# A change to a kernel

A Trainium2 kernel in Tile for eight cores. Each change is traced through the code before it is run; then its result is given, and at the end why.

## The inputs

From the reference program:

~~~python
kernel_name = 'mk_vit_tower_cls_d1_tok_img1024_r4_31c033'
~~~

The reference program's inputs, by name, type and shape, before any split over the cores:

~~~text
x: bfloat16 [64, 3, 96, 96]
cls_tok: bfloat16 [1, 1, 256]
L0_tok_W: bfloat16 [256, 768]
L0_tok_b: bfloat16 [256]
L0_tok_pos_embd: bfloat16 [1, 36, 256]
L0_attn_Wq: bfloat16 [256, 256]
L0_attn_Wk: bfloat16 [256, 256]
L0_attn_Wv: bfloat16 [256, 256]
L0_attn_Wo: bfloat16 [256, 256]
L0_ffn_gate_w: bfloat16 [16, 256]
L0_ffn_gate_bias: bfloat16 [16]
L0_ffn_w1: bfloat16 [16, 128, 256]
L0_ffn_w2: bfloat16 [16, 256, 128]
L0_ffn_w3: bfloat16 [16, 128, 256]
L0_ffn_ws1: bfloat16 [128, 256]
L0_ffn_ws2: bfloat16 [256, 128]
L0_ffn_ws3: bfloat16 [128, 256]
~~~

## The kernel

This version passes the check below.

~~~python
from contextlib import ExitStack
from concourse import bass, mybir
from concourse.replica_groups import get_cc_xor_peer_info
BF = mybir.dt.bfloat16
F32 = mybir.dt.float32
ALU = mybir.AluOpType
ACTF = mybir.ActivationFunctionType
AX = mybir.AxisListType
ET = mybir.EngineType
TILES = [(0, 3), (3, 3), (6, 2)]
ROWS = [(0, 40), (40, 128), (168, 128)]
BIG = 1.0e30
def input_shard_spec():
    e = ("core_a", "core_b", "hbm")
    return {
        "x": (e, None, None, None),
        "L0_ffn_w1": (e, None, None),
        "L0_ffn_w2": (e, None, None),
        "L0_ffn_w3": (e, None, None),
    }
def kernel(tc, ins, outs):
    nc = tc.nc
    ins = {k: v[tuple(slice(None) for _ in v.shape)] for k, v in ins.items()}
    out = outs[0][:, :, :]
    x = ins["x"]
    PE, V, S, G = nc.tensor, nc.vector, nc.scalar, nc.gpsimd
    with ExitStack() as ctx:
        const = ctx.enter_context(tc.tile_pool(name="const", bufs=1))
        work = ctx.enter_context(tc.tile_pool(name="work", bufs=2))
        small = ctx.enter_context(tc.tile_pool(name="small", bufs=6))
        hpool = ctx.enter_context(tc.tile_pool(name="hp", bufs=17))
        dpool = ctx.enter_context(tc.tile_pool(name="dram", bufs=1, space=bass.MemoryType.DRAM))
        psh = ctx.enter_context(tc.psum_pool(name="psh", bufs=1))
        psb = ctx.enter_context(tc.psum_pool(name="psb", bufs=1))
        turns, order = [0], [0, 1, 2, 3, 4]
        def ps(shape, dt=F32, bank=None):
            if bank is None:
                bank = order[turns[0] % 5]
                turns[0] += 1
            return psb.tile(shape, dt, name=f"b{bank}", tag=f"b{bank}")
        def f32(t):
            names = "abcde"[:len(t.shape) - 1]
            return t.rearrange(f"p {' '.join(names)} -> p ({' '.join(names)})").bitcast(F32)
        xs = const.tile([96, 3, 768], BF, name="xs")
        W_sb = const.tile([128, 2, 768], BF, name="W_sb")
        Wt_ = ins["L0_tok_W"].rearrange("(a p) d -> p a d", p=128)
        def load_x(c):
            nc.sync.dma_start(out=xs[:, c, :], in_=x[:, c].rearrange("b (r h) w -> b r (h w)", h=8))
        def load_W(k0, k1):
            nc.sync.dma_start(out=W_sb[:, :, k0 * 128:k1 * 128], in_=Wt_[:, :, k0 * 128:k1 * 128])
        load_x(0)
        load_x(1)
        load_W(0, 2)
        load_x(2)
        load_W(2, 4)
        load_W(4, 6)
        w13 = const.tile([128, 2, 2, 256], BF, name="w13")
        w2n = const.tile([128, 2, 2, 128], BF, name="w2n")
        nc.sync.dma_start(out=w13[:, 0], in_=ins["L0_ffn_w1"].rearrange("e i d -> i e d"))
        nc.sync.dma_start(out=w13[:, 1], in_=ins["L0_ffn_w3"].rearrange("e i d -> i e d"))
        nc.sync.dma_start(out=w2n[:], in_=ins["L0_ffn_w2"].rearrange("e (a p) i -> p e a i", p=128))
        wz = const.tile([128, 256], BF, name="wz")
        V.memset(wz[:], 0.0)
        zt = const.tile([128, 1], F32, name="zt")
        V.memset(zt[:], 0.0)
        posb = const.tile([128, 256], BF, name="posb")
        V.memset(posb[:], 0.0)
        nc.sync.dma_start(out=posb[0:1, :], in_=ins["cls_tok"][0])
        nc.sync.dma_start(out=posb[1:37, :], in_=ins["L0_tok_pos_embd"][0])
        nc.sync.dma_start(out=posb[37:38, :], in_=ins["L0_tok_b"].unsqueeze(0))
        Wq = const.tile([128, 2, 256], BF, name="Wq")
        Wk = const.tile([128, 2, 256], BF, name="Wk")
        Wv = const.tile([128, 2, 256], BF, name="Wv")
        Wo = const.tile([128, 2, 256], BF, name="Wo")
        for t, n in ((Wk, "Wk"), (Wq, "Wq"), (Wv, "Wv"), (Wo, "Wo")):
            nc.sync.dma_start(out=t[:], in_=ins["L0_attn_" + n].rearrange("(a p) d -> p a d", p=128))
        gw = const.tile([16, 256], BF, name="gw")
        nc.sync.dma_start(out=gw[:], in_=ins["L0_ffn_gate_w"])
        gbias = const.tile([128, 16], BF, name="gbias")
        nc.sync.dma_start(out=gbias[:], in_=ins["L0_ffn_gate_bias"].partition_broadcast(128))
        ws13 = const.tile([128, 2, 256], BF, name="ws13")
        ws2 = const.tile([128, 2, 128], BF, name="ws2")
        nc.sync.dma_start(out=ws13[:, 0], in_=ins["L0_ffn_ws1"])
        nc.sync.dma_start(out=ws13[:, 1], in_=ins["L0_ffn_ws3"])
        ident = const.tile([128, 128], BF, name="ident")
        G.memset(f32(ident[:]), 0.0)
        G.affine_select(out=ident[:], in_=ident[:], compare_op=ALU.not_equal, fill=1.0,
                        base=0, pattern=[[-1, 128]], channel_multiplier=1)
        nident = const.tile([128, 128], BF, name="nident")
        G.memset(f32(nident[:]), 0.0)
        G.affine_select(out=nident[:], in_=nident[:], compare_op=ALU.not_equal, fill=-1.0,
                        base=0, pattern=[[-1, 128]], channel_multiplier=1)
        sel_t = const.tile([128, 296], BF, name="sel")
        G.memset(sel_t[:].bitcast(F32), 0.0)
        sel = sel_t[:].rearrange("p (b n) -> p b n", n=37)
        G.affine_select(out=sel, in_=sel, compare_op=ALU.not_equal, fill=1.0,
                        base=-37, pattern=[[0, 8], [0, 37]], channel_multiplier=1)
        G.memset(sel[:, :, 0:1], 0.0)
        for r in (0, 64):
            G.affine_select(out=sel, in_=sel, compare_op=ALU.not_equal, fill=1.0,
                            base=-r, pattern=[[0, 8], [-1, 37]], channel_multiplier=1)
        patchT = const.tile([128, 6, 8, 37], BF, name="patchT")
        G.memset(patchT[:, :, :, 0:1], 0.0)
        mhalf = const.tile([128, 1], F32, name="mhalf")
        G.memset(mhalf[:], -0.5)
        hm = const.tile([128, 8], F32, name="hm")
        G.memset(hm[:], 1.0)
        G.affine_select(out=hm[:], in_=hm[:], compare_op=ALU.is_ge, fill=0.0,
                        base=0, pattern=[[-16, 8]], channel_multiplier=1)
        G.affine_select(out=hm[:], in_=hm[:], compare_op=ALU.is_ge, fill=0.0,
                        base=15, pattern=[[16, 8]], channel_multiplier=-1)
        hm4 = const.tile([128, 4], F32, name="hm4")
        G.tensor_tensor(out=hm4[:], in0=hm[:, 0:4], in1=hm[:, 4:8], op=ALU.add)
        cmask = const.tile([128, 37], BF, name="cmask")
        G.memset(cmask[:], 0.0)
        for r in (0, 64):
            G.affine_select(out=cmask[r:r + 64], in_=cmask[r:r + 64], compare_op=ALU.is_ge, fill=-BIG,
                            base=0, pattern=[[-1, 37]], channel_multiplier=1)
        pexp = []
        for T in range(3):
            t = const.tile([111, 18, 37], BF, name=f"pexp{T}")
            G.memset(t[:, 16:18, :], 0.0)
            pexp.append(t)
        qz = const.tile([128, 2, 8 * 148], BF, name="qz")
        V.memset(qz[:], 0.0)
        ptz = [const.tile([111, 6, 462], BF, name=f"ptz{T}") for T in range(3)]
        for T in range(2):
            S.copy(out=ptz[T][:, :, :350].bitcast(F32), in_=zt[:111].unsqueeze(2).broadcast_to([111, 6, 175]))
        vexp_t = const.tile([111, 8 * 306], BF, name="vexp")
        vexp = vexp_t[:].rearrange("p (b r g d) -> p b r g d", b=8, r=3, g=6)
        vsb = const.tile([128, 3, 3, 6, 17], BF, name="vsb")
        vdram = dpool.tile([296, 3, 6, 17], BF, name="vdram")
        gb05 = const.tile([128, 16], F32, name="gb05")
        comb = const.tile([128, 160], BF, name="comb")
        G.memset(comb[:, 48:160], 0.0)
        yts = const.tile([128, 2, 128], BF, name="yts")
        G.memset(yts[:], 0.0)
        mv2 = const.tile([128, 2, 2], F32, name="mv2")
        rs2 = const.tile([128, 2], F32, name="rs2")
        gs8 = const.tile([128, 3, 8], F32, name="gs8")
        ob = const.tile([128, 3, 256], BF, name="ob")
        oall = const.tile([128, 3, 7, 256], BF, name="oall")
        G.memset(ptz[2][:, :, :240].bitcast(F32), 0.0)
        G.memset(vexp_t[:].bitcast(F32), 0.0)
        G.memset(vsb[:, :, :, 5, 0:16], 0.0)
        G.memset(vsb[:, :, :, :, 16], 1.0)
        G.memset(gs8[:], -BIG)
        def filler(n, rhs, K, bank=None):
            if n:
                fill = ps([128, 256], F32, bank)
                for _ in range(n):
                    PE.matmul(fill[:], lhsT=wz[:K, 0:128], rhs=rhs, start=True, stop=True, skip_group_check=True)
        filler(11, wz[:], 128)
        xsv = xs[:].rearrange("p j (ph wp pw) -> p j wp ph pw", ph=8, wp=6)
        xg = const.tile([96, 3, 6, 8, 16], BF, name="xg")
        for j in range(3):
            V.tensor_copy(out=xg[:, j], in_=xsv[:, j])
        pT4 = patchT[:].rearrange("p (c u) b n -> p c u b n", u=2)
        pTf = patchT[:].rearrange("p k b n -> p k (b n)")
        sel_f = sel_t[:]
        WT = const.tile([128, 6, 2, 128], BF, name="WT")
        WTf = WT[:].rearrange("p k a e -> p k (a e)")
        gT = const.tile([128, 2, 16], BF, name="gT")
        wmine = const.tile([128, 2, 6, 128], BF, name="wmine")
        h_ps, spare = [], []
        with tc.manual_schedule(engines={ET.PE, ET.Activation, ET.DVE}):
            Vc, Sc = V.tensor_copy, S.copy
            def patches(c, *parts):
                n = 6 // len(parts)
                for i, (bank, copy) in enumerate(parts):
                    p = ps([128, n, 8, 6, 2], BF, bank)
                    pf = p[:].rearrange("p w b h u -> p w (b h u)")
                    for w in range(n):
                        PE.transpose(pf[:, w], xg[:, c, i * n + w].rearrange("p a b -> p (a b)"), ident[0:96, 0:96])
                    dst = pT4[:, c, :, :, 1:37].rearrange("p u b (h w) -> p w b h u", w=6)
                    copy(out=dst[:, i * n:(i + 1) * n], in_=p[:])
            def weights(c, bank, copy):
                p = ps([128, 2, 2, 128], BF, bank)
                for k in range(2):
                    for a in range(2):
                        PE.transpose(p[:, k, a, :], W_sb[:, a, (2 * c + k) * 128:(2 * c + k + 1) * 128], ident[:])
                copy(out=WT[:, 2 * c:2 * c + 2], in_=p[:])
            patches(0, (0, Sc))
            filler(1, wz[:], 128, 4)
            patches(1, (1, Sc))
            weights(0, 4, Vc)
            patches(2, (2, Sc), (3, Sc))
            weights(1, 0, Vc)
            weights(2, 1, Vc)
            def own_weights(e, p, lo, hi):
                for k in range(lo, hi):
                    m, a = divmod(k, 2)
                    PE.transpose(p[:, k], w13[:, m, e, a * 128:(a + 1) * 128] if m < 2 else w2n[:, e, a, :], ident[:])
            own0 = ps([128, 6, 128], BF, 4)
            for T in range(3):
                t = psh.tile([128, 512], F32, name=f"h{T}", tag=f"h{T}")
                h_ps.append(t[:, 0:256])
                spare.append(t[:, 256:512])
            def embed(T, lo, hi):
                t0 = ROWS[T][0]
                for k in range(lo, hi):
                    PE.matmul(h_ps[T], lhsT=pTf[:, k, t0:t0 + 128], rhs=WTf[:, k, :], start=(k == 0), stop=False)
                if hi == 6:
                    PE.matmul(h_ps[T], lhsT=sel_f[:, t0:t0 + 128], rhs=posb[:], start=False, stop=True)
            embed(0, 0, 2)
            own_weights(0, own0, 0, 4)
            embed(0, 2, 4)
            embed(1, 0, 2)
            embed(0, 4, 6)
            own_weights(0, own0, 4, 6)
            S.copy(out=wmine[:, 0], in_=own0[:])
            embed(1, 2, 6)
            embed(2, 0, 6)
            p = ps([128, 2, 16], BF, 3)
            for a in range(2):
                PE.transpose(p[:, a], gw[:, a * 128:(a + 1) * 128], ident[:16, :16])
            S.copy(out=gT[:], in_=p[:])
            own1 = ps([128, 6, 128], BF, 2)
            own_weights(1, own1, 0, 6)
            filler(3, WT[:, 0].rearrange("p a e -> p (a e)"), 128)
        walls = [const.tile([128, 8, 768], BF, name=f"wall{e}") for e in range(2)]
        def broadcast(e):
            with tc.collective(replica_groups=[list(range(8))], shared_outs=[walls[e][:]], sems=1) as cc:
                inc = cc.remote_dma_broadcast_einops(walls[e][:], wmine[:, e].rearrange("p s i -> p (s i)"),
                                                     remote_sem=cc.sems[0], repeat="R p f -> S p R f")
                cc.wait_inc(cc.sems[0], inc, acquire=[walls[e][:]])
        broadcast(0)
        xnT = const.tile([128, 2, 296], BF, name="xnT")
        x2T = const.tile([128, 2, 296], BF, name="x2T")
        kT = const.tile([128, 2, 296], BF, name="kT")
        oT = const.tile([128, 2, 296], BF, name="oT")
        kexp = const.tile([128, 2, 4, 296], BF, name="kexp")
        sts, mvs, rss, nbs, xcs, xns = {}, {}, {}, {}, {}, {}
        sps, mxs, qps, os_, rcs, ons = {}, {}, {}, {}, {}, {}
        def span(T):
            b0, ni = TILES[T]
            return b0, ni, ni * 37, b0 * 37
        def rows(T):
            return ROWS[T]
        def stats(T):
            stats_a(T)
            stats_b(T)
        def stats_a(T):
            P = 128
            st = small.tile([128, 6], F32, name="st")
            V.bn_stats(out=st[:P], in_=h_ps[T][:P, :])
            sts[T] = st
        def stats_b(T):
            stats_c(T)
            stats_d(T)
        def stats_c(T):
            P, st = 128, sts[T]
            mv = small.tile([128, 2], F32, name="mv")
            V.bn_aggr(out=mv[:P], in_=st[:P])
            mvs[T] = mv
        def stats_d(T):
            P, mv = 128, mvs[T]
            rs = small.tile([128, 1], F32, name="rs")
            V.tensor_scalar(out=mv[:P, 1:2], in0=mv[:P, 1:2], scalar1=1e-5, scalar2=None, op0=ALU.add)
            G.tensor_tensor(out=rs[:P], in0=mv[:P, 1:2], in1=mhalf[:P], op=ALU.pow)
            rss[T] = rs
        def negmean(T, eng=V):
            P = 128
            nb = small.tile([128, 1], F32, name="nb")
            eng.tensor_scalar(out=nb[:P], in0=mvs[T][:P, 0:1], scalar1=rss[T][:P], scalar2=-1.0, op0=ALU.mult, op1=ALU.mult)
            nbs[T] = nb
        def norm(T, act=False):
            P = 128
            xn = work.tile([128, 256], BF, name="xn", bufs=3)
            if act:
                S.activation(out=xn[:P], in_=h_ps[T][:P, :], func=ACTF.Identity, scale=rss[T][:P], bias=nbs[T][:P])
            else:
                V.tensor_scalar(out=xn[:P], in0=h_ps[T][:P, :], scalar1=mvs[T][:P, 0:1], scalar2=rss[T][:P],
                                op0=ALU.subtract, op1=ALU.mult)
            xns[T] = xn
        def center(T, act=False):
            P = 128
            xc = work.tile([128, 256], F32, name="xc", bufs=2)
            if act:
                nb = small.tile([128, 1], F32, name="nb")
                V.tensor_scalar(out=nb[:P], in0=mvs[T][:P, 0:1], scalar1=-1.0, scalar2=None, op0=ALU.mult)
                S.activation(out=xc[:P], in_=h_ps[T][:P, :], func=ACTF.Identity, bias=nb[:P])
            else:
                V.tensor_scalar(out=xc[:P], in0=h_ps[T][:P, :], scalar1=mvs[T][:P, 0:1], scalar2=None, op0=ALU.subtract)
            xcs[T] = xc
        def unit(T, act=False):
            P = 128
            xn = work.tile([128, 256], BF, name="xn", bufs=3)
            if act:
                S.mul(out=xn[:P], in_=xcs[T][:P], mul=rss[T][:P])
            else:
                V.tensor_scalar(out=xn[:P], in0=xcs[T][:P], scalar1=rss[T][:P], scalar2=None, op0=ALU.mult)
            xns[T] = xn
        def turn(T, dst, copy, bank):
            t0, P = rows(T)
            p = ps([128, 2, 128], BF, bank)
            for a in range(2):
                PE.transpose(p[:, a, :], xns[T][:, a * 128:(a + 1) * 128], ident[:])
            copy(out=dst[:, :, t0:t0 + P], in_=p[:, :, :P])
        VALUES = [(0, 128, 0), (128, 128, 0), (192, 104, 64)]
        def values(i, bank):
            t0, n, lo = VALUES[i]
            p = ps([128, 256], F32, bank)
            for a in range(2):
                PE.matmul(p[:n], lhsT=xnT[:, a, t0:t0 + n], rhs=Wv[:, a, :], start=(a == 0), stop=(a == 1))
            return p
        def values_out(i, p, copy):
            t0, n, lo = VALUES[i]
            copy(out=vsb[lo:n, i, :, 0:5, 0:16], in_=p[lo:n, 0:240].rearrange("p (g r d) -> p r g d", r=3, d=16))
            copy(out=vsb[lo:n, i, 0, 5, 0:16], in_=p[lo:n, 240:256])
            return nc.sync.dma_start(out=vdram[t0 + lo:t0 + n], in_=vsb[lo:n, i])
        def spread_values(lo, hi):
            for r in range(3):
                nc.sync.dma_start(out=vexp[r * 37:(r + 1) * 37, lo:hi, r].rearrange("k b g d -> k b (g d)"),
                                  in_=vdram[lo * 37:hi * 37, r].rearrange("(b k) g d -> k b (g d)", k=37))
        def projection(W, c, bank):
            p = ps([128, 296], F32, bank)
            for a in range(2):
                PE.matmul(p[:], lhsT=W[:, a, c * 128:(c + 1) * 128], rhs=xnT[:, a, :], start=(a == 0), stop=(a == 1))
            return p
        def mask_keys(c, ms):
            for m in ms:
                V.tensor_scalar(out=kexp[:, c, m, :], in0=kT[:, c, :], scalar1=hm4[:, m:m + 1], scalar2=None, op0=ALU.mult)
        def mask_keys_pool(c, m):
            G.tensor_tensor(out=kexp[:, c, m, :], in0=kT[:, c, :], in1=hm4[:, m:m + 1].broadcast_to([128, 296]), op=ALU.mult)
        def spread_queries(c):
            S.mul(out=qz[:, c].rearrange("p (b s) -> p b s", s=148)[:, :, :37],
                  in_=qps[c][:].rearrange("p (b t) -> p b t", t=37), mul=0.25)
        def scores(T, j, bank):
            b0, ni, P, t0 = span(T)
            if bank is None:
                parts = [(c, c + 1, spare[c][:111, 0:148].rearrange("p (c m k) -> p c m k", c=1, k=37)) for c in range(2)]
            else:
                parts = [(0, 2, ps([111, 2, 4, 37], F32, bank)[:])]
            for lo, hi, s in parts:
                PE.matmul(s[:P].rearrange("p c m k -> p (c m k)"), lhsT=sel_t[64 * j:64 * j + 64, t0:t0 + P],
                          rhs=cmask[64 * j:64 * j + 64].unsqueeze(1).broadcast_to([64, 4 * (hi - lo), 37]),
                          start=bank is not None, stop=True, skip_group_check=True)
            sps[T, j] = parts
        def scores_of(T, j, c):
            b0, ni, P, t0 = span(T)
            s = next(s[:P, c - lo] for lo, hi, s in sps[T, j] if lo <= c < hi)
            for i in range(ni):
                b = b0 + i
                PE.matmul(s.rearrange("p m k -> p (m k)"),
                          lhsT=qz[64 * j:64 * j + 64, c, b * 148 - 37 * i:b * 148 - 37 * i + P],
                          rhs=kexp[64 * j:64 * j + 64, c, :, b * 37:(b + 1) * 37],
                          start=False, stop=True, skip_group_check=True)
        def maxima(T, j):
            P = span(T)[2]
            mx = small.tile([111, 8], BF, name="mx")
            for lo, hi, s in sps[T, j]:
                V.tensor_reduce(out=mx[:P, 4 * lo:4 * hi], in_=s[:P].rearrange("p c m k -> p (c m) k"), axis=AX.X, op=ALU.max)
            mxs[T, j] = mx
        def shift(T, j):
            P = span(T)[2]
            for lo, hi, s in sps[T, j]:
                PE.matmul(s[:P].rearrange("p c m k -> p (c m k)"), lhsT=nident[:P, :P],
                          rhs=mxs[T, j][:P, 4 * lo:4 * hi].unsqueeze(2).broadcast_to([P, 4 * (hi - lo), 37]),
                          start=False, stop=True, skip_group_check=True)
        def exps(T, j):
            P = span(T)[2]
            for lo, hi, s in sps[T, j]:
                S.activation(out=pexp[T][:P, 0:16].rearrange("p (c j m) k -> p c j m k", j=2, m=4)[:, lo:hi, j],
                             in_=s[:P], func=ACTF.Exp)
        def probsT(T, *copies):
            P, ni = span(T)[2], span(T)[1]
            pef = pexp[T][:].rearrange("p h k -> p (h k)")
            dst = ptz[T][:, :, :148 * ni].rearrange("p g (i s) -> p g i s", s=148)[:, :, :, :37]
            n = 6 // len(copies)
            for j, (bank, copy) in enumerate(copies):
                pt = ps([111, n, 112], BF, bank)
                for g in range(n):
                    PE.transpose(pt[:, g, :P], pef[:P, (j * n + g) * 111:(j * n + g + 1) * 111], ident[:P, :P])
                copy(out=dst[:, j * n:(j + 1) * n], in_=pt[:, :, 0:P].rearrange("p g (i t) -> p g i t", t=37))
        def attend(T, bank):
            b0, ni, P, t0 = span(T)
            o = ps([128, 18, 17], F32, bank)
            of = o[:].rearrange("p h d -> p (h d)")
            for g in range(6):
                for i in range(ni):
                    PE.matmul(of[:, g * 51:g * 51 + 51], lhsT=ptz[T][:, g, i * 111:i * 111 + 128],
                              rhs=vexp[:, b0 + i, :, g, :],
                              start=(i == 0), stop=(i == ni - 1))
            os_[T] = o
        def recip(T):
            P, o = span(T)[2], os_[T]
            rc = small.tile([111, 16], F32, name="rc")
            V.reciprocal(out=rc[:P], in_=o[:P, 0:16, 16])
            rcs[T] = rc
        def scale(T):
            P, o, rc = span(T)[2], os_[T], rcs[T]
            on = work.tile([111, 16, 16], BF, name="on", bufs=3)
            V.tensor_tensor(out=on[:P], in0=o[:P, 0:16, 0:16], in1=rc[:P].unsqueeze(2).broadcast_to([P, 16, 16]), op=ALU.mult)
            ons[T] = on
        def oturn(T, copy, bank):
            P, t0 = span(T)[2:]
            onf = ons[T][:].rearrange("p h d -> p (h d)")
            p = ps([128, 2, 112], BF, bank)
            for a in range(2):
                PE.transpose(p[:, a, :P], onf[:P, a * 128:(a + 1) * 128], ident[:P, :P])
            copy(out=oT[:, :, t0:t0 + P], in_=p[:, :, :P])
        def project(T):
            t0, P = rows(T)
            for a in range(2):
                PE.matmul(h_ps[T][:P], lhsT=oT[:, a, t0:t0 + P], rhs=Wo[:, a, :], start=False, stop=(a == 1), skip_group_check=True)
        wsT = const.tile([128, 6, 128], BF, name="wsT")
        def shared_weights(bank):
            p = ps([128, 6, 128], BF, bank)
            for s_ in range(6):
                m, a = divmod(s_, 2)
                PE.transpose(p[:, s_], ws13[:, m, a * 128:(a + 1) * 128] if m < 2 else ws2[:, a, :], ident[:])
            return p
        def gate_logits(T):
            t0, P = rows(T)
            for a in range(2):
                PE.matmul(lg[:, T, :], lhsT=x2T[:, a, t0:t0 + 128], rhs=gT[:, a, :], start=(a == 0), stop=(a == 1))
        Vc, Sc = V.tensor_copy, S.copy
        with tc.manual_schedule(engines={ET.PE, ET.Activation, ET.DVE, ET.Pool}):
            stats(0)
            stats(1)
            negmean(0)
            stats(2)
            norm(0, act=True)
            center(2, act=True)
            norm(1)
            turn(0, xnT, Sc, 0)
            G.tensor_scalar(out=gb05[:], in0=gbias[:], scalar1=0.5, scalar2=None, op0=ALU.add)
            S.copy(out=wmine[:, 1, 0:3], in_=own1[:, 0:3])
            filler(2, xns[0][:], 128, 3)
            unit(2)
            turn(1, xnT, Sc, 1)
            t0, P = rows(2)
            for a, bank, copy in ((0, 0, Sc), (1, 3, Vc)):
                p = ps([128, 128], BF, bank)
                PE.transpose(p[:, :P], xns[2][:P, a * 128:(a + 1) * 128], ident[:P, :P])
                copy(out=xnT[:, a, t0:t0 + P], in_=p[:, :P])
            S.copy(out=wmine[:, 1, 3:6], in_=own1[:, 3:6])
            sent = values_out(0, values(0, 4), Vc)
            with tc.issue_after(sent.ins):
                nc.sync.dma_start(out=ws2[:], in_=ins["L0_ffn_ws2"].rearrange("(a p) i -> p a i", p=128))
            kp = [projection(Wk, 0, 3)]
            S.copy(out=kT[:, 0, :], in_=kp[0][:])
            values_out(1, values(1, 1), Sc)
            kp.append(projection(Wk, 1, 0))
            S.copy(out=kT[:, 1, :], in_=kp[1][:])
            mask_keys(0, (0, 1))
            mask_keys_pool(0, 3)
            mask_keys_pool(1, 2)
            values_out(2, values(2, 2), Vc)
            mask_keys(0, (2,))
            qps[0] = projection(Wq, 0, 4)
            spread_queries(0)
            mask_keys(1, (0, 1, 3))
            qps[1] = projection(Wq, 1, 3)
            spread_queries(1)
            spread_values(0, 3)
            spread_values(3, 8)
            scores(0, 0, 1)
            scores(0, 1, 0)
            scores_of(0, 0, 0)
            scores_of(0, 1, 0)
            scores(1, 0, 4)
            scores(1, 1, 2)
            scores(2, 0, 3)
            scores(2, 1, None)
            scores_of(0, 0, 1)
            maxima(0, 0)
            scores_of(0, 1, 1)
            maxima(0, 1)
            for j in range(2):
                scores_of(1, j, 0)
                scores_of(1, j, 1)
                maxima(1, j)
            for j in range(2):
                scores_of(2, j, 0)
                scores_of(2, j, 1)
                maxima(2, j)
            for j in range(2):
                shift(0, j)
                exps(0, j)
            gate0 = small.tile([111, 1], BF, name="gate0")
            G.tensor_copy(out=gate0[:74], in_=mxs[2, 1][:74, 0:1])
            broadcast(1)
            for j in range(2):
                shift(1, j)
                exps(1, j)
            probsT(0, (1, Vc))
            for j in range(2):
                shift(2, j)
                exps(2, j)
            probsT(1, (4, Vc))
            attend(0, 0)
            recip(0)
            probsT(2, (3, Sc), (1, Vc))
            attend(1, 2)
            scale(0)
            recip(1)
            attend(2, 4)
            oturn(0, Sc, 1)
            scale(1)
            recip(2)
            scale(2)
            oturn(1, Sc, 3)
            project(0)
            oturn(2, Sc, 0)
            tl = const.tile([1, 1], F32, name="tl")
            S.activation(out=tl[:], in_=pexp[2][0:1, 15, 0:1], func=ACTF.Silu)
            stats_a(0)
            stats_c(0)
            project(1)
            stats_a(1)
            stats_d(0)
            project(2)
            stats_a(2)
            for T in (1, 2):
                V.bn_aggr(out=mv2[:, T - 1], in_=sts[T][:])
                mvs[T], rss[T] = mv2[:, T - 1], rs2[:, T - 1:T]
            V.tensor_scalar(out=mv2[:, :, 1], in0=mv2[:, :, 1], scalar1=1e-5, scalar2=None, op0=ALU.add)
            G.tensor_tensor(out=rs2[:], in0=mv2[:, :, 1], in1=mhalf[:].broadcast_to([128, 2]), op=ALU.pow)
            center(1, act=True)
            center(2)
            norm(0)
            p = shared_weights(4)
            lg = ps([128, 3, 16], F32, 0)
            unit(2, act=True)
            unit(1)
            late = ons[2][:].rearrange("p h d -> p (h d)")[:74]
            filler(11, late, 74, 1)
            turn(0, x2T, Sc, 2)
            turn(1, x2T, Sc, 3)
            turn(2, x2T, Vc, 1)
            filler(2, late, 74, 2)
            gate_logits(0)
            gate_logits(1)
            gate_logits(2)
            V.tensor_copy(out=wsT[:, 0:3], in_=p[:, 0:3])
            V.tensor_copy(out=wsT[:, 3:6], in_=p[:, 3:6])
            N = 128
            th = const.tile([128, 3, 16], F32, name="th")
            S.activation(out=th[:N], in_=lg[:N], func=ACTF.Tanh, scale=0.5)
            sb = const.tile([128, 3, 4, 4], F32, name="sb")
            sbf = sb[:].rearrange("p t g e -> p t (g e)")
            V.scalar_tensor_tensor(out=sbf[:N], in0=th[:N], scalar=0.5, in1=gb05[:N].unsqueeze(1).broadcast_to([N, 3, 16]),
                                   op0=ALU.mult, op1=ALU.add)
            V.tensor_reduce(out=gs8[:N, :, 0:4], in_=sb[:N], axis=AX.X, op=ALU.max)
            m8 = const.tile([128, 3, 8], F32, name="m8")
            for T in range(3):
                V.max(out=m8[:N, T, :], in_=gs8[:N, T, :])
            V.memset(m8[:N, :, 2:8], -2 * BIG)
            gr = const.tile([128, 3, 8], F32, name="gr")
            for T in range(3):
                V.match_replace(out=gr[:N, T, :], in_to_replace=m8[:N, T, :], in_values=gs8[:N, T, :], imm_value=2 * BIG)
            pen = const.tile([128, 3, 4], F32, name="pen")
            V.tensor_scalar(out=pen[:N], in0=gr[:N, :, 0:4], scalar1=BIG, scalar2=-BIG, op0=ALU.is_lt, op1=ALU.mult)
            sm2 = const.tile([128, 3, 16], F32, name="sm2")
            V.tensor_tensor(out=sm2[:N].rearrange("p t (g e) -> p t g e", g=4), in0=sb[:N],
                            in1=pen[:N].unsqueeze(3).broadcast_to([N, 3, 4, 4]), op=ALU.add)
            n8 = const.tile([128, 3, 8], F32, name="n8")
            rep = const.tile([128, 3, 16], F32, name="rep")
            for T in range(3):
                V.max(out=n8[:N, T, :], in_=sm2[:N, T, :])
            V.memset(n8[:N, :, 4:8], -2 * BIG)
            for T in range(3):
                V.match_replace(out=rep[:N, T, :], in_to_replace=n8[:N, T, :], in_values=sm2[:N, T, :], imm_value=2 * BIG)
            sc = const.tile([128, 3, 16], F32, name="sc")
            sc_ins = G.tensor_scalar(out=sc[:N], in0=th[:N], scalar1=0.5, scalar2=0.5, op0=ALU.mult, op1=ALU.add)
            V.scalar_tensor_tensor(out=comb[:, 0:48].rearrange("p (t e) -> p t e", e=16), in0=rep[:N], scalar=BIG, in1=sc[:N], op0=ALU.is_gt, op1=ALU.mult)
            cT = const.tile([16, 296], BF, name="cT")
            cdram = dpool.tile([16, 296], BF, name="cdram")
            cball = const.tile([128, 16, 296], BF, name="cball")
            def spread_comb():
                p = ps([128, 296], BF)
                for T, (t0, P) in enumerate(ROWS):
                    PE.transpose(p[:, t0:t0 + 128], comb[:, T * 16:T * 16 + 128], ident[:])
                V.tensor_copy(out=cT[:], in_=p[:16])
                nc.sync.dma_start(out=cdram[:], in_=cT[:])
                pairs = cdram[:].rearrange("(r e) t -> e r t", e=2)
                for k in range(4):
                    nc.sync.dma_start(out=cball[:, k * 4:(k + 1) * 4, :],
                                      in_=pairs[k // 2, k % 2 * 4:k % 2 * 4 + 4].partition_broadcast(128))
            wsrc = [walls[e // 8][:, e % 8, :] for e in range(16)]
            wsrc.append(wsT[:].rearrange("p s i -> p (s i)"))
            us, sls, hts = [], [], []
            turns[0], order[:] = 0, (2, 3, 1, 4, 0)
            def expert(e):
                w = wsrc[e]
                p1, p3 = ps([128, 296]), ps([128, 296])
                for p, o in ((p1, 0), (p3, 256)):
                    for a in range(2):
                        PE.matmul(p[:], lhsT=w[:, o + a * 128:o + (a + 1) * 128], rhs=x2T[:, a, :],
                                  start=(a == 0), stop=(a == 1))
                sl = hpool.tile([128, 296], BF, name="sl")
                S.activation(out=sl[:], in_=p1[:], func=ACTF.Silu)
                u = hpool.tile([128, 296], BF, name="u")
                S.copy(out=u[:], in_=p3[:])
                sls.append(sl)
                us.append(u)
            def hidden(*experts):
                for e in experts:
                    ht = hpool.tile([128, 296], BF, name="ht")
                    V.tensor_tensor(out=ht[:], in0=us[e][:], in1=sls[e][:], op=ALU.mult)
                    hts.append(ht)
            def weigh(*experts):
                for e in experts:
                    hc = hpool.tile([128, 296], BF, name="hc")
                    (G if e % 4 == 3 else V).tensor_tensor(out=hc[:], in0=cball[:, e], in1=hts[e][:], op=ALU.mult)
                    hts[e] = hc
            def y_matmul(T, e):
                t0 = rows(T)[0]
                PE.matmul(h_ps[T][:], lhsT=hts[e][:, t0:t0 + 128], rhs=wsrc[e][:, 512:768],
                          start=False, stop=(e == 15), skip_group_check=True)
            with tc.issue_after(sc_ins.ins):
                G.memset(f32(oall[:]), 0.0)
            for e in range(4):
                expert(e)
            hidden(0, 1)
            for e in range(4, 14):
                expert(e)
                if e == 5:
                    spread_comb()
                if e > 4:
                    hidden(e - 3)
            weigh(0, 1, 2, 3)
            expert(14)
            hidden(11, 12)
            weigh(4, 5, 6, 7)
            expert(15)
            hidden(13, 14)
            weigh(8, 9, 10, 11)
            expert(16)
            hidden(15, 16)
            weigh(12, 13, 14, 15)
            yt = ps([128, 2, 40])
            early, late = range(8), (16, *range(8, 16))
            def yt_matmul(e):
                for a in range(2):
                    PE.matmul(yt[:, a, :], lhsT=wsrc[e][:, 512 + a * 128:512 + (a + 1) * 128], rhs=hts[e][:, 0:40],
                              start=(e + a == 0), stop=(e == 15), skip_group_check=True)
            for e in early:
                y_matmul(1, e)
            for e in early:
                y_matmul(2, e)
            for e in early:
                yt_matmul(e)
            for e in late:
                y_matmul(1, e)
            for e in late:
                yt_matmul(e)
            S.copy(out=yts[:, :, 0:40], in_=yt[:])
            for e in late[:4]:
                y_matmul(2, e)
            for a in range(2):
                PE.matmul(h_ps[0][:, a * 128:(a + 1) * 128], lhsT=yts[:, a, :], rhs=ident[:], start=False, stop=True,
                          skip_group_check=True)
            for e in late[4:]:
                y_matmul(2, e)
        ov = out.rearrange("(r b) n d -> r (b n) d", r=8)
        with tc.collective(replica_groups=[list(range(8))], shared_outs=[oall[:]], sems=5) as cc:
            done = {}
            for T, copy in ((1, V.tensor_copy), (0, V.tensor_copy), (2, S.copy)):
                t0, P = ROWS[T]
                copy(out=ob[:P, T, :], in_=h_ps[T][:P, :])
                (S if T == 2 else nc.sync).dma_start(out=ov[0, t0:t0 + P, :], in_=ob[:P, T, :])
            for arm in tc.SwitchCoreId([ET.Pool, ET.SP], n=256):
                rank = arm.logical % 8
                peers = [get_cc_xor_peer_info(arm.logical - rank + r, r, node_id_4=arm.node_id_4) for r in range(8)]
                for T in (1, 0, 2):
                    t0, P = ROWS[T]
                    if rank == 0:
                        if T == 1:
                            cc.wait_entry_barrier(synchronizes=[oall[:]])
                        cc.wait_inc(cc.sems[T], sum(bin(p.peer_dma_mask).count("1") for p in peers[1:]),
                                    acquire=[oall[:, T]])
                        nc.sync.dma_start(out=ov[1:8, t0:t0 + P, :].rearrange("r p d -> p r d"), in_=oall[:P, T])
                    else:
                        p = peers[rank]
                        n = bin(p.peer_dma_mask).count("1")
                        sent = done.setdefault(n, (*cc.sems, None)[3 + len(done)])
                        cc.remote_dma(oall[:P, T, rank - 1, :], ob[:P, T, :], remote_sem=cc.sems[T], pid=p.peer_pid,
                                      routing_id=p.peer_routing_id, dma_engine_mask=p.peer_dma_mask, local_sem=sent)
                        cc.wait_inc(sent, n, acquire_for_writing=[ob[:P, T, :]], block_collective=T == 2)
~~~

## The check

Each version is built for the chip and then run in the instruction-level simulator with its race detector on. The run must end, and the outputs must be finite and agree with the reference within bounds. A version can fail by a data race, a semaphore race, a deadlock, NaN or inf, wrong values, a read of memory that it has not written, or a refusal by the build. The simulator fills memory that was never written with NaN and refuses most reads of bytes that still belong to an earlier tile. Tile gives a tile its slot at its first write; tiles of one tag take their slots in the order in which the code first writes them, while other ready work may be reordered; a deadlock over slots is found when the kernel is built. The race detector takes semaphore waits and drains, with what follows from them, as order. Queue order serves between TensorE's matmuls and transposes, except in the row-tile case below; on another engine it does not order a compute instruction's write after an earlier compute instruction's read, whatever the distance. It also counts as data races, when nothing orders them, two engines on one PSUM bank and 32-partition quadrant, reads included; two matmuls from different row tiles of one tiling mode into one bank and quadrant; and two Pool instructions in which different Q7 cores both read or both write the same 16 partitions, the cores being counted from each operand's start partition. A wait on an engine's compute instruction covers its earlier compute instructions. Most reads of SBUF or PSUM bytes last written under another tensor's name are refused, padding included.

## Change 1, to the kernel above

~~~diff
--- before.py
+++ after.py
@@ -54,11 +54,6 @@
         load_x(2)
         load_W(2, 4)
         load_W(4, 6)
-        w13 = const.tile([128, 2, 2, 256], BF, name="w13")
-        w2n = const.tile([128, 2, 2, 128], BF, name="w2n")
-        nc.sync.dma_start(out=w13[:, 0], in_=ins["L0_ffn_w1"].rearrange("e i d -> i e d"))
-        nc.sync.dma_start(out=w13[:, 1], in_=ins["L0_ffn_w3"].rearrange("e i d -> i e d"))
-        nc.sync.dma_start(out=w2n[:], in_=ins["L0_ffn_w2"].rearrange("e (a p) i -> p e a i", p=128))
         wz = const.tile([128, 256], BF, name="wz")
         V.memset(wz[:], 0.0)
         zt = const.tile([128, 1], F32, name="zt")
@@ -68,6 +63,11 @@
         nc.sync.dma_start(out=posb[0:1, :], in_=ins["cls_tok"][0])
         nc.sync.dma_start(out=posb[1:37, :], in_=ins["L0_tok_pos_embd"][0])
         nc.sync.dma_start(out=posb[37:38, :], in_=ins["L0_tok_b"].unsqueeze(0))
+        w13 = const.tile([128, 2, 2, 256], BF, name="w13")
+        w2n = const.tile([128, 2, 2, 128], BF, name="w2n")
+        nc.sync.dma_start(out=w13[:, 0], in_=ins["L0_ffn_w1"].rearrange("e i d -> i e d"))
+        nc.sync.dma_start(out=w13[:, 1], in_=ins["L0_ffn_w3"].rearrange("e i d -> i e d"))
+        nc.sync.dma_start(out=w2n[:], in_=ins["L0_ffn_w2"].rearrange("e (a p) i -> p e a i", p=128))
         Wq = const.tile([128, 2, 256], BF, name="Wq")
         Wk = const.tile([128, 2, 256], BF, name="Wk")
         Wv = const.tile([128, 2, 256], BF, name="Wv")
@@ -202,19 +202,14 @@
                     PE.matmul(h_ps[T], lhsT=pTf[:, k, t0:t0 + 128], rhs=WTf[:, k, :], start=(k == 0), stop=False)
                 if hi == 6:
                     PE.matmul(h_ps[T], lhsT=sel_f[:, t0:t0 + 128], rhs=posb[:], start=False, stop=True)
-            embed(0, 0, 2)
+            for T in range(3):
+                embed(T, 0, 2)
+            embed(0, 2, 6)
+            embed(1, 2, 6)
             own_weights(0, own0, 0, 4)
-            embed(0, 2, 4)
-            embed(1, 0, 2)
-            embed(0, 4, 6)
+            S.copy(out=wmine[:, 0, 0:4], in_=own0[:, 0:4])
+            embed(2, 2, 6)
             own_weights(0, own0, 4, 6)
-            S.copy(out=wmine[:, 0], in_=own0[:])
-            embed(1, 2, 6)
-            embed(2, 0, 6)
-            p = ps([128, 2, 16], BF, 3)
-            for a in range(2):
-                PE.transpose(p[:, a], gw[:, a * 128:(a + 1) * 128], ident[:16, :16])
-            S.copy(out=gT[:], in_=p[:])
             own1 = ps([128, 6, 128], BF, 2)
             own_weights(1, own1, 0, 6)
             filler(3, WT[:, 0].rearrange("p a e -> p (a e)"), 128)
@@ -224,7 +219,6 @@
                 inc = cc.remote_dma_broadcast_einops(walls[e][:], wmine[:, e].rearrange("p s i -> p (s i)"),
                                                      remote_sem=cc.sems[0], repeat="R p f -> S p R f")
                 cc.wait_inc(cc.sems[0], inc, acquire=[walls[e][:]])
-        broadcast(0)
         xnT = const.tile([128, 2, 296], BF, name="xnT")
         x2T = const.tile([128, 2, 296], BF, name="x2T")
         kT = const.tile([128, 2, 296], BF, name="kT")
@@ -419,13 +413,19 @@
         with tc.manual_schedule(engines={ET.PE, ET.Activation, ET.DVE, ET.Pool}):
             stats(0)
             stats(1)
+            V.tensor_copy(out=wmine[:, 0, 4:6], in_=own0[:, 4:6])
             negmean(0)
             stats(2)
+            broadcast(0)
             norm(0, act=True)
             center(2, act=True)
             norm(1)
             turn(0, xnT, Sc, 0)
             G.tensor_scalar(out=gb05[:], in0=gbias[:], scalar1=0.5, scalar2=None, op0=ALU.add)
+            p = ps([128, 2, 16], BF, 4)
+            for a in range(2):
+                PE.transpose(p[:, a], gw[:, a * 128:(a + 1) * 128], ident[:16, :16])
+            S.copy(out=gT[:], in_=p[:])
             S.copy(out=wmine[:, 1, 0:3], in_=own1[:, 0:3])
             filler(2, xns[0][:], 128, 3)
             unit(2)
~~~

### Trace

**Step 1. Hunks in order.**
- Hunks 1 and 2 move the tiles `w13`, `w2n` and their three loads behind the `wz`, `zt` and `posb` work. They touch SBUF only, in pool `const`, with unchanged sizes.
- Hunk 3 reorders `embed` over banks h0, h1, h2. It splits the `own0` copy (bank b4) so that only slots 0:4 go to `wmine[:, 0]`, and removes the `gT` transposes from bank b3.
- Hunk 4 removes `broadcast(0)` from between the two manual blocks.
- Hunk 5 adds `V.tensor_copy(out=wmine[:, 0, 4:6], in_=own0[:, 4:6])`, puts `broadcast(0)` after `stats(2)`, and puts the `gT` transposes in bank b4 after `turn(0, ...)`.

**Step 2. Moved loads.** Are `w13` and `w2n` read before their writers are traced? The first reader is `own_weights(0, own0, 0, 4)`, far below, and the same three `dma_start` calls cover both tiles entirely. The tiles keep their names and shapes. Nothing between the old and new place reads them.

**Step 3. Embed order.** The loop gives `embed(0,0,2)`, `embed(1,0,2)`, `embed(2,0,2)`, then 2:6 for T = 0, 1, 2. For each T, k=0 carries `start=True`, k=1..5 carry `start=False`, and at `hi == 6` the `posb` matmul stops the group. Each T therefore has 6+1 matmuls, each k once.

Three groups are now open together. Could one start clear another's bits? The Trainium skill's PSUM page states that `first_mm` clears the written quadrants of one 2 KiB bank. Each `h{T}` tile is [128, 512] F32, 2048 bytes, so each T has its own bank. The transposes of `own0` go into b4, a fourth bank. The `spare` halves are first written by `scores(2, 1, None)`, much later. The sums stay whole.

Inputs: k=0,1 of `pTf` come from `patches(0, ...)`, and `WT` k=0,1 from `weights(0, 4, Vc)`. All are traced earlier, as are those for k=2..5. The loop leaves Python `T` at 2, and later helpers take T as a parameter.

**Step 4. The `own0` bank.** `own0` is [128, 6, 128] BF, 1536 bytes, in b4. The sequence is:
- PE writes slots 0..3: m=0 for k=0,1 and m=1 for k=2,3.
- ACT copies 0:4.
- PE runs `embed(2, 2, 6)` and then writes slots 4,5 from `w2n[:, 0, a, :]`.
- In the second block DVE copies 4:6.

Can the PE write of slots 4,5 meet the ACT read of 0:4 in one bank? The byte ranges differ (0..1023 against 1024..1535), but they lie in one tensor and one bank, and Tile orders two engines on the same bank of one tensor. PE waits for ACT, and ACT waits only for PE's earlier slots, so there is no cycle. The DVE copy follows the PE writes as a plain read after write, and those PE writes already follow the ACT read, so the ACT and DVE reads cannot coincide.

The transposes clear accumulate bits in b4, but no accumulation is open there. The previous b4 tile, from `weights(0, 4, Vc)`, has its DVE reader before it in the code.

**Step 5. Coverage of `wmine[:, 0]`.** Does the broadcast read unwritten slots? ACT writes 0:4 and DVE writes 4:6, which is all six slots of 128. Both are traced before `broadcast(0)`, whose source is `wmine[:, e]`. Later ACT copies write `wmine[:, 1, 0:3]` and `wmine[:, 1, 3:6]`, disjoint bytes. The DVE copy is legal: PSUM source, SBUF destination, BF both sides, [128, 2, 128] on each side.

**Step 6. `broadcast(0)` in a manual block that includes Pool.** Program order now binds the collective's Pool part. If the wait for `inc` sits on Pool, can it stop something that a sender needs?

Pool's ordered list begins with the `pow` of `stats(0)`, `stats(1)` and `stats(2)`, then the broadcast, then `gb05`, `mask_keys_pool` and so on. Each `pow` needs DVE's `mv`, which needs `h_ps`, which PE finishes in the first block without any later Pool work. The Pool memsets and selects that `embed` depends on are ahead through data dependence.

58-text DVE reaches its copy after `stats(1)` with no wait on a Pool result. Every core sends before it waits for `inc`, and no core's send in `broadcast(0)` depends on another's wait for `inc`. Pool work behind the wait is delayed, not blocked for ever.

`walls[0]` has no earlier accessor on the core. Remote arrival is counted by `cc.sems[0]`, and `acquire=[walls[e][:]]` covers the readers in `expert(e)`. `broadcast(1)` still comes afterwards, with its own `tc.collective` and semaphore, so the order of collectives is the same on all cores.

**Step 7. `gT` in b4.** `p = ps([128, 2, 16], BF, 4)` is first written after `turn(0, xnT, Sc, 0)`. With `bufs=1` it needs `own0` released. The last reader of `own0` is the DVE copy, which stands earlier on DVE's list and depends only on PE's first block. DVE then does `negmean(0)`, `stats(2)`, the `nb` of `center(2, act=True)`, `norm(1)`; PE's `turn(0)` waits for ACT's `norm(0)`, which needs `negmean(0)`. This is a chain with no loop.

The next b4 tile is `values(0, 4)`. It waits for `S.copy(out=gT[:], in_=p[:])`, which ACT issues after the `turn(0)` copy and before `wmine[:, 1, 0:3]`. PE's intervening work, `filler(2, xns[0][:], 128, 3)` and `turn(1, ...)`, uses b3 and b1, whose older tiles are read in the first block or hold only filler output.

Row tiles: the gw transposes use K=16 from partition 0, both in the same row tile. The K=128 writes of `own0` are separated from them by the DVE copy, and the later K=128 writes by the ACT copy. No conflicting pair is open at once.

`gT` is first read in `gate_logits(0)`, long after. The name `p` is reassigned before each later use.

**Step 8. Bank rotation and b3.** Did removing bank 3's `gT` tile move the automatic rotation? It passed an explicit bank, and `turns` advances only for `bank is None`. The first-block `filler(3, ...)` still takes b1. The next b3 tile after `patches(2, ...)` is now the filler's; its release depends on the ACT copy of the patches.

**Step 9. Weighing.** No fault was found. The riskiest new access is the late split of `own0`, read by ACT and then by DVE with a PE write between. It is closed by the same-tensor bank ordering and the placement of `V.tensor_copy(out=wmine[:, 0, 4:6], ...)` before both `broadcast(0)` and the new b4 tile. The remaining doubt is how the builder places the collective's Pool instructions in the manual order; the printed `broadcast(1)` stands in the same kind of block. The forecast is that the version passes.

Verdict before the run: it passes the check (chance of passing: 87 in 100).

### Result

The version passed the check.

## Why change 1 passed

A near version read memory that it had not written, or went out of bounds:

~~~text
concourse.bass_interp.WorkerFailure: Worker process crashed during simulation: 1 (exit code 1), 2 (exit code 1), 3 (exit code 1), 4 (exit code 1), 5 (exit code 1)
Worker 1 raised RuntimeError: Attempt to read data for sbuf tensor wmine_241 (id: 49) accessed memory that's partially uninitialized
(The other workers' errors are in this exception's `raised`, and on stderr.)
~~~

From that version to this one:

~~~diff
--- before.py
+++ after.py
@@ -220,5 +220,4 @@
                                                      remote_sem=cc.sems[0], repeat="R p f -> S p R f")
                 cc.wait_inc(cc.sems[0], inc, acquire=[walls[e][:]])
-        broadcast(0)
         xnT = const.tile([128, 2, 296], BF, name="xnT")
         x2T = const.tile([128, 2, 296], BF, name="x2T")
@@ -418,4 +417,5 @@
             negmean(0)
             stats(2)
+            broadcast(0)
             norm(0, act=True)
             center(2, act=True)
~~~

`wmine[:, 0]` now has two writers. `S.copy(out=wmine[:, 0, 0:4], in_=own0[:, 0:4])` is in the first block, and `V.tensor_copy(out=wmine[:, 0, 4:6], in_=own0[:, 4:6])` is in the second. `broadcast(0)` sends all six slots. Tile derives a dependence from the accesses recorded before an instruction, so the send is tied to both copies only if both precede it in the code.

This version places `broadcast(0)` after `stats(2)`, below the DVE copy. That placement keeps the read of slots 4 and 5 whole.

The near version differs only in calling `broadcast(0)` before the second manual block. There the DVE copy comes later in the code, so it can only be ordered after the send as a later write. The send reads slots 4 and 5 before they are written, and the message names `wmine_241` as "partially uninitialized", which fits slots 0 to 3 being written and 4 and 5 not.

In the kernel before the change the early call was protected by `S.copy(out=wmine[:, 0], in_=own0[:])`, which wrote all six slots first. The deciding rule, that a read must follow its writers in the code, comes from the code order and Tile's tracking, and the message bears it out.

On a chip. No chip run of this version is shown, and a pass in the simulator leaves that open.

The trace in hindsight. The forecast was right. Step 5 decided it: slots 0:4 by ACT and 4:6 by DVE give six, both before `broadcast(0)`. The recount agrees.

Step 6 is too wide where it says "Pool work behind the wait is delayed, not blocked for ever": here `cc.wait_inc` on `cc.sems[0]`, without `block_collective=True`, itself executes nothing and holds no engine. This core's later accesses to `walls[0]`, named in `acquire=`, wait for the count. The step's start, "If the wait for `inc` sits on Pool", was a guess about the builder, and step 9 carried that doubt on. The pass settles that the placement builds and ends in the simulator.

Step 7 is false where it limits PE's work between the `gT` transposes and `values(0, 4)` to b3 and b1. The two `xns[2]` transposes also stand there, in b0 and b3, and b0's older tile, from `turn(0, xnT, Sc, 0)`, is read by ACT in the second block. That ACT copy stands before the `gT` copy on ACT's list, so no loop arises.

The recounts in steps 3, 4 and 8 hold: seven matmuls per T, 1536 bytes for `own0`, bank b1 for `filler(3, ...)`.

To carry over. When a change splits the copy that fills a send's source buffer, check that every part's writer stands above the send in the code, since the send waits only for writers traced before it.
